# A change to a kernel

A Trainium2 kernel in raw Bass. Each change is traced through the code before it is run; then its result is given, and at the end why.

## The inputs

From the reference program:

~~~python
kernel_name = 'mk_seq_postln_d1_jaxref_r4_790da4'
~~~

The reference program's inputs, by name, type and shape:

~~~text
L0_attn_x: float32 [2, 2048, 256]
L0_attn_norm_w: float32 [256]
L0_attn_norm_b: float32 [256]
L0_attn_in_proj_w: float32 [1024, 256]
L0_attn_conv_w: float32 [512, 1, 4]
L0_attn_conv_b: float32 [512]
L0_attn_x_proj_w: float32 [33, 512]
L0_attn_dt_w: float32 [512, 1]
L0_attn_dt_b: float32 [512]
L0_attn_A_log: float32 [512, 16]
L0_attn_D_skip: float32 [512]
L0_attn_out_proj_w: float32 [256, 512]
L0_ffn_router_w: float32 [256, 8]
L0_ffn_router_b: float32 [8]
L0_ffn_w1: float32 [8, 256, 1024]
L0_ffn_b1: float32 [8, 1024]
L0_ffn_w2: float32 [8, 1024, 256]
L0_ffn_b2: float32 [8, 256]
~~~

## The kernel

This version passes the check below. Parts that the changes do not touch are left out, as marked.

~~~python
from contextlib import ExitStack
import concourse.bass as bass
from concourse import mybir
F32 = mybir.dt.float32
BF16 = mybir.dt.bfloat16
U32 = mybir.dt.uint32
ALU = mybir.AluOpType
ACT = mybir.ActivationFunctionType
P = 128
DIM = 256
DI = 512
DG = DI // P
KD = DIM // P
NST = 16
TAPS = 4
BATCH, SEQ = 2, 2048
TOK = BATCH * SEQ
NT = TOK // P
SEC = 512
QT = SEC // P
NB = NST // QT
STEPS = NB * DG
TPB = SEQ // P
XR = 12
EXPERTS, HID, CAP = 8, 1024, 640
SLOTS = EXPERTS * CAP
ST = CAP // P
HG = HID // P
HALF = CAP // 2
ROW = DIM + 2
EPS = 1e-5
FAR = 1.0e6
LEAD = QT + 2
BACK = LEAD + QT
RT = 10
LAG = 5
FT = 4
SCAN0 = STEPS
U0 = 2 * STEPS
# ... lines 40 to 45 left out
def past(n):
    return n + 1
def build(nc, x, norm_w, norm_b, in_w, conv_w, conv_b, xp_w, dt_w, dt_b, a_log, d_skip, out_w,
          router_w, router_b, w1, b1, w2, b2, out):
    with ExitStack() as ctx:
        scope = [ctx]
        def sb(name, shape, dt=F32):
            return scope[0].enter_context(nc.sbuf_tensor(name, shape, dt))
        def sem(name):
            return ctx.enter_context(nc.semaphore(name))
        b_rows = nc.dram_tensor("b_rows", [NT // QT, NST, SEC], F32, kind="Internal").ap()
        slot_rows = nc.dram_tensor("slot_rows", [SLOTS, ROW], F32, kind="Internal").ap()
        y_rows = nc.dram_tensor("y_rows", [TOK, DIM], F32, kind="Internal").ap()
        banks = ctx.enter_context(nc.psum_tensor("banks", [P, 8, 512], F32))
        hT_ps = [banks[:, 2, :], banks[:, 3, :]]
        front_a, front_b = banks[:, 4, :], banks[:, 5, :]
# ... lines 62 to 104 left out
        sz = sb("sz", [P, RT, DG, P])
# ... lines 106 to 112 left out
        b_bc = sb("b_bc", [P, 2, NB, SEC])
# ... lines 114 to 182 left out
        z_psum = sem("z_psum")
        halo_in = sem("halo_in")
        xi_done = sem("xi_done")
        conv_psum = sem("conv_psum")
        sz_done = sem("sz_done")
        xct_done = sem("xct_done")
        xc_done = sem("xc_done")
        xp_psum = sem("xp_psum")
        xp_done = sem("xp_done")
        b_stored = sem("b_stored")
        b_loaded = sem("b_loaded")
# ... lines 194 to 200 left out
        u_ready = sem("u_ready")
# ... lines 202 to 209 left out
        y_done = sem("y_done")
# ... lines 211 to 218 left out
        y_stored = sem("y_stored")
# ... lines 220 to 261 left out
        out_st = [sem("out_st_even"), sem("out_st_odd")]
        def apart(eng):
            eng.nop(nofuse=True)
        SPANS = {"A": (0, NT),
                 "B": (1, NT + 1),
                 "F": (2, NT + 2),
                 "L": (LEAD - 1, NT + LEAD - 1),
                 "C": (LEAD, NT + LEAD),
                 "E": (LEAD + 1, NT + LEAD + 1),
                 "D": (BACK, NT + BACK),
                 "R": (BACK + 1, NT + BACK + 1)}
        def phases(names):
            ends = sorted({n for s in names for n in SPANS[s]})
            return [(a, b, [s for s in names if SPANS[s][0] <= a and b <= SPANS[s][1]])
                    for a, b in zip(ends, ends[1:])]
        def tcol(t):
            return bass.ds((t % QT) * P, P)
        block = ctx.enter_context(nc.Block())
        @block.sync
        def _(sp):
            def load_expert(e, k):
                sp.dma_start(w1_sb[k][:, :, :], w1[e].rearrange("(k p) n -> p k n", p=P)).then_inc(w_in[k], 16)
                sp.dma_start(w2_sb[k][:, :, :], w2[e].rearrange("(g p) n -> p g n", p=P)).then_inc(w_in[k], 16)
# ... lines 285 to 301 left out
            for first, last, stages in phases("ABLDR"):
                with sp.Fori(first, last) as i:
                    t, b, c1, p, q = i, i - 1, i - LEAD + 1, i - BACK, i - BACK - 1
                    if "A" in stages:
# ... lines 306 to 308 left out
                        sp.dma_start(x_ring[:, (t + 1) % XR, :],
                                     x.rearrange("(t p) d -> t p d", p=P)[(t + 1) % NT, :, :])\
                            .then_inc(x_loaded, 16)
                    if "R" in stages:
                        sp.wait_ge(x1_done, past(q + 1))
                        sp.dma_start(y_rows.rearrange("(t p) d -> t p d", p=P)[q, :, :],
                                     x1_tile[:, :]).then_inc(y_stored, 16)
                    if "B" in stages:
                        sp.wait_ge(xp_done, past(3 * (b + 1)))
                        sp.dma_start(b_rows[b // QT, :, tcol(b)], bt_tile[1:1 + NST, :]).then_inc(b_stored, 16)
                    if "L" in stages:
                        sp.wait_ge(b_stored, 16 * QT * (c1 // QT + 1) + 16)
                        apart(sp)
                        sp.wait_ge(u_ready, STEPS * c1 + U0 - STEPS)
                        sp.dma_start(b_bc[:, c1 % 2, :, :].rearrange("p n t -> p (n t)"),
                                     b_rows.rearrange("s n t -> (s n t)").rearrange("(c r) -> c r", r=NB * SEC)[c1, :]
                                     .partition_broadcast(P)).then_inc(b_loaded, 16)
            sp.wait_ge(scattered, 32 * NT + 16)
            sp.wait_ge(y_stored, 16 * NT + 16)
            for k in range(2):
                sp.dma_start(xg[:, k], slot_rows.rearrange("(e t p) c -> e p t c", p=P, t=ST)[k])\
# ... lines 330 to 345 left out
            for s in range(NT // FT):
                sp.wait_ge(fo_done, FT * (s + 1))
                sp.dma_start(out_v[s], yo[:, s % 2]).then_inc(out_st[s % 2], 16)
                if s + 2 < NT // FT:
                    sp.dma_start(yt[:, s % 2], y_v[s + 2]).then_inc(yt_in[s % 2], 16)
            sp.wait_ge(out_st[0], 16 * (NT // FT // 2))
            sp.wait_ge(out_st[1], 16 * (NT // FT // 2))
        @block.gpsimd
        def _(pool):
# ... lines 355 to 383 left out
            def make_u(c, k):
                j, g = k // DG, k % DG
                if k == 0:
                    pool.wait_ge(dx_done, past(QT * (c // QT) + QT))
                    pool.wait_ge(b_loaded, 16 * (c + 1))
                pool.wait_ge(scans_done, STEPS * c + k - 3 + SCAN0)
                apart(pool)
                pool.tensor_tensor(u[:, k % 4, :], dx[:, (c // QT) % 2, g, :], b_bc[:, c % 2, j, :],
                                   ALU.mult).then_inc(u_ready, 1)
            def make_delta(f, c, scanning):
                pool.wait_ge(sprelu_done, past(f + 1))
                pool.wait_ge(spln_done, f + 1)
                if scanning:
                    pool.wait_ge(scans_done, STEPS * QT * (c // QT) + SCAN0)
                apart(pool)
                pool.tensor_tensor(delta[:, (f // QT) % 2, :, tcol(f)], sp_ln[:, :, :], sp_relu[:, :, :],
                                   ALU.add).then_inc(delta_done, 1)
            def make_dx(f):
                pool.wait_ge(delta_done, past(f + 1))
                pool.wait_ge(xc_done, past(f + 1))
                apart(pool)
                pool.tensor_tensor(dx[:, (f // QT) % 2, :, tcol(f)], delta[:, (f // QT) % 2, :, tcol(f)],
                                   xc[:, f % RT, :, :], ALU.mult).then_inc(dx_done, 1)
            def number_rows(q):
                pool.wait_ge(scattered, 32 * q + 16)
                apart(pool)
                pool.tensor_copy(rows[:, :, DIM + 1], token_no[:, bass.ds(q, 1)].to_broadcast([P, 2]))\
                    .then_inc(ids_done, 1)
            def dispatch(q, k):
                if k == 0:
                    pool.wait_ge(slot_done, q + 1)
                    pool.wait_ge(gate_done, past(q + 1))
                    pool.wait_ge(x1_copied, past(q + 1))
                    pool.wait_ge(ids_done, q + 1)
                apart(pool)
                pool.indirect_dma_start(
                    slot_rows[:, :], bass.IndirectOffsetOnAxis(ap=slot[:, k:k + 1], axis=0),
                    rows[:, k, :], None, bounds_check=SLOTS - 1, oob_is_err=False).then_inc(scattered, 16)
            for first, last, stages in phases("FCR"):
                with pool.Fori(first, last) as i:
                    f, c, q = i - 2, i - LEAD, i - BACK - 1
                    for k in range(STEPS):
                        if "C" in stages:
                            make_u(c, k)
                        if "F" in stages and k == 2:
                            make_delta(f, c, "C" in stages)
                        if "F" in stages and k == 5:
                            make_dx(f)
                        if "R" in stages and k == 8:
                            number_rows(q)
                        if "R" in stages and k in (14, 15):
                            dispatch(q, k - 14)
            pool.wait_ge(scattered, 32 * NT + 16)
            pool.wait_ge(y_stored, 16 * NT + 16)
            pool.dma_start(b2_bc[:, :, :].rearrange("p e d -> p (e d)"),
                           b2.rearrange("e d -> (e d)").partition_broadcast(P)).then_inc(added, 16)
            def add_rows(e, k):
                pool.wait_ge(added, 16 * ST * e + 16)
                pool.sem_inc(landed, 1)
                apart(pool)
                pool.wait_ge(gidx_done, e + 1)
                for t in range(ST):
                    pool.wait_ge(eow_done, past(ST * e + t + 1))
                    apart(pool)
                    pool.indirect_dma_start(
                        y_rows[:, :], bass.IndirectOffsetOnAxis(ap=gidx[:, k, t:t + 1], axis=0), eo_w[:, k, t, :],
                        None, bounds_check=TOK - 1, oob_is_err=False, compute_op=ALU.add).then_inc(added, 16)
# ... lines 451 to 462 left out
        def _(act):
            for count, credit in ((scans_done, SCAN0), (u_ready, U0), (hT_psum, HT0), (acc_done, ACC0),
                                  (carry_saved, CARRY0), (acc_zeroed, ACCZ0), (gelu_done, GEL0), (eob_done, EOB0),
                                  (b_stored, 16), (y_stored, 16)):
                act.sem_inc(count, credit)
            for count in (xc_done, y_done, sz_done, yT_psum, z_psum, conv_psum, xi_done, dx_done, dt_psum, delta_done,
                          gate_done, down_psum, xp_done, pos_done, lg_done, sprelu_done, xgT_done, xnT_psum, o_psum,
                          x1_done, x1_copied, gexp_done, cnt_psum, taken_done, eow_done, landed, r_done, x1T_done,
# ... lines 471 to 479 left out
            def decay(c, k):
                j, g = k // DG, k % DG
                if k == 0:
                    act.wait_ge(delta_done, past(QT * (c // QT) + QT))
                act.wait_ge(scans_done, STEPS * c + k - 3 + SCAN0)
                act.activation(decays[k % 4], delta[:, (c // QT) % 2, g, :], ACT.Exp,
                               scale=nega[:, bass.ds((c % QT) * NB + j, 1), g]).then_inc(decay_ready, 1)
            def clear_acc(p):
                act.wait_ge(acct_done, p + 1)
                act.activation(acc[:, (p // QT) % 2, p % QT, :], zero[:, 0:1].to_broadcast([P, DI]), ACT.Copy)\
                    .then_inc(acc_zeroed, 1)
            def front_inverse_std(t):
                act.wait_ge(mv1_done, t + 1)
                apart(act)
                act.activation(veps[:, 0:1], mv[:, 0, 1:2], ACT.Ln, bias=eps[:, 0:1]).then_inc(veps1_done, 1)
                act.wait_ge(veps1_done, t + 1)
                act.activation(rstd[:, 0:1], veps[:, 0:1], ACT.Exp, scale=-0.5).then_inc(rstd1_done, 1)
            def back_inverse_std(p):
                act.wait_ge(mv2_done, p + 1)
                apart(act)
                act.activation(veps2[:, :], mv2[:, 1:2], ACT.Ln, bias=eps[:, 0:1]).then_inc(veps2_done, 1)
                act.wait_ge(veps2_done, p + 1)
                act.activation(rstd2[:, :], veps2[:, :], ACT.Exp, scale=-0.5).then_inc(rstd2_done, 1)
            def take_xnT(t):
                act.wait_ge(xnT_psum, past(t + 1))
                act.wait_ge(z_psum, past(t))
                for k in range(KD):
                    act.activation(xnT[:, k, :], front_a[:, k * P:(k + 1) * P], ACT.Identity,
                                   bias=nb_sb[:, k:k + 1], scale=nw_sb[:, k:k + 1]).then_inc(xnT_done, 1)
            def take_xi(t):
                act.wait_ge(xi_psum, t + 1)
                act.wait_ge(conv_psum, past(t))
                act.wait_ge(xi_done, past(2 * t))
                act.activation(xi[:, :, 0:TAPS - 1], halo[:, t // TPB, :, :], ACT.Copy).then_inc(halo_in, 1)
                ps = front_b.rearrange("p (g t) -> p g t", g=DG)
                act.activation(xi[:, :, TAPS - 1:], ps, ACT.Copy).then_inc(xi_done, 1)
                act.wait_ge(halo_in, t + 1)
                apart(act)
                act.activation(halo[:, t // TPB, :, :], ps[:, :, P - TAPS + 1:P], ACT.Copy).then_inc(xi_done, 1)
            def take_z_xc(t, back, p):
                act.wait_ge(z_psum, past(t + 1))
                if back:
                    act.wait_ge(y_done, past(p + 1))
                act.activation(sz[:, t % RT, :, :], front_a.rearrange("p (g t) -> p g t", g=DG),
                               ACT.Silu).then_inc(sz_done, 1)
                act.wait_ge(conv_psum, past(t + 1))
                act.wait_ge(xc_done, past(t))
                for g in range(DG):
                    act.activation(xc_tile[:, g, :], front_b[:, g * P:(g + 1) * P], ACT.Silu,
                                   bias=cb_sb[:, g:g + 1]).then_inc(xct_done, 1)
                act.preload_act_table_set("natural_log_exp_and_others")
            def keep_xc(b, back, q):
                act.wait_ge(xct_done, DG * (b + 1))
                if back:
                    act.wait_ge(yT_psum, past(q + 1))
                act.activation(xc[:, b % RT, :, :], xc_tile[:, :, :], ACT.Copy).then_inc(xc_done, 1)
            def take_xp(t):
                act.wait_ge(xp_psum, t + 1)
                act.wait_ge(b_stored, 16 * t + 16)
                act.activation(bt_tile[:, :], front_a[0:1 + NST, 0:P], ACT.Copy).then_inc(xp_done, 1)
                act.wait_ge(dt_psum, past(t))
                act.activation(xp0[0:1, :], front_a[0:1, 0:P], ACT.Copy).then_inc(xp_done, 1)
                act.activation(c_sb[:, (t // QT) % 3, t % QT, :], front_a[:, P:P + NST], ACT.Copy)\
                    .then_inc(xp_done, 1)
            def softplus_part(b, n):
                v = front_b.rearrange("p (g t) -> p g t", g=DG)
                if n == 0:
                    act.wait_ge(dt_psum, past(b + 1))
                    act.wait_ge(delta_done, past(b))
                    act.activation(sp_ln[:, :, :], v, ACT.Abs).then_inc(spabs_done, 1)
                if n == 1:
                    act.activation(sp_relu[:, :, :], v, ACT.Relu).then_inc(sprelu_done, 1)
                if n == 2:
                    act.wait_ge(spabs_done, b + 1)
                    act.activation(sp_ln[:, :, :], sp_ln[:, :, :], ACT.Exp, scale=-1.0).then_inc(spexp_done, 1)
                if n == 3:
                    act.wait_ge(spexp_done, b + 1)
                    act.activation(sp_ln[:, :, :], sp_ln[:, :, :], ACT.Ln, bias=1.0).then_inc(spln_done, 1)
            def fill_rows(q):
                act.wait_ge(x1_done, past(q + 1))
                act.wait_ge(scattered, 32 * q + 16)
                act.activation(rows[:, :, 0:DIM],
                               x1_tile[:, :].rearrange("p (a d) -> p a d", a=1).to_broadcast([P, 2, DIM]), ACT.Copy)\
                    .then_inc(x1_copied, 1)
            def take_x1T(q):
                act.wait_ge(x1T_psum, past(q + 1))
                act.activation(x1T[:, :, :].rearrange("p k t -> p (k t)"), back_a[:, 0:KD * P], ACT.Copy)\
                    .then_inc(x1T_done, 1)
            def gate_exps(p):
                act.wait_ge(negmax_done, p + 1)
                act.wait_ge(gate_done, past(p))
                act.activation(gexp[:, :], logits[:, :], ACT.Exp, bias=negmax[:, 0:1], accum_out=gden[:, 0:1])\
                    .then_inc(gexp_done, 1)
                act.activation(gtop[:, :], top8[:, 0:2], ACT.Exp, bias=negmax[:, 0:1]).then_inc(gexp_done, 1)
# ... lines 574 to 576 left out
            for first, last, stages in phases("ABCDR"):
                with act.Fori(first, last) as i:
                    t, c, p, q = i, i - LEAD, i - BACK, i - BACK - 1
                    for k in range(STEPS):
                        if "C" in stages:
                            decay(c, k)
                        if "B" in stages and k == 0:
                            keep_xc(t - 1, "R" in stages, q)
                        if "R" in stages and k == 3:
                            fill_rows(q)
                        if "R" in stages and k == 4:
                            take_x1T(q)
                        if "A" in stages and k == 6:
                            take_xnT(t)
                        if "R" in stages and k == 8:
                            gate_exps(q)
                        if "A" in stages and k == 9:
                            take_xi(t)
                        if "B" in stages and k == 10:
                            if "C" in stages:
                                act.wait_ge(acc_done, QT * NST * (c // QT) + ACC0)
                            take_xp(t - 1)
                        if "D" in stages and k == 11:
# ... lines 600 to 604 left out
                            softplus_part(t - 1, k - 11)
                        if "A" in stages and k == 14:
                            front_inverse_std(t + 1)
                        if "D" in stages and k == 15:
                            back_inverse_std(p)
                    if "A" in stages:
                        take_z_xc(t, "D" in stages, p)
            def gelu(e, k):
                act.wait_ge(down_psum, past(ST * e))
                for m in range(HG):
                    act.wait_ge(up_psum, HG * e + m + 1)
                    pair = banks[:, 2 * (m % 2):2 * (m % 2) + 2, 0:HALF]
                    act.activation(hid[:, m, :].rearrange("p (a b) -> p a b", a=2), pair, ACT.Gelu,
                                   bias=b1_sb[:, e, m:m + 1]).then_inc(gelu_done, 1)
            act.wait_ge(scattered, 32 * NT + 16)
            with act.Fori(0, EXPERTS // 2) as pair:
                e = 2 * pair
# ... lines 622 to 633 left out
        def _(pe):
            pe.wait_ge(masks_made, 8)
            def state_sums(c, k):
                j, tt = k // DG, k % DG
                if tt == 0:
                    pe.wait_ge(scans_done, STEPS * c + DG * (j + 1) + SCAN0)
                pe.wait_ge(acc_done, STEPS * c + k - 1 + ACC0)
                for g in range(DG):
                    mm = pe.transpose(hT_ps[k % 2][:, g * P:(g + 1) * P], h[:, j % 2, g, tt * P:(tt + 1) * P],
                                      ident[:, :])
                mm.then_inc(hT_psum, 1)
            def x_norm_T(t):
                pe.wait_ge(xn_done, t + 1)
                pe.wait_ge(sz_done, past(t))
                for k in range(KD):
                    mm = pe.transpose(front_a[:, k * P:(k + 1) * P], xn[:, k * P:(k + 1) * P], ident[:, :])
                mm.then_inc(xnT_psum, 1)
            def project_in(half, bank, m):
                for k in range(KD):
                    mm = pe.matmul(bank[:, m * P:(m + 1) * P],
                                   in_sb[:, k, half * DI + m * P:half * DI + (m + 1) * P], xnT[:, k, :],
                                   start=(k == 0), stop=(k == KD - 1))
                return mm
            def convolve(g):
                for j in range(TAPS):
                    mm = pe.matmul(front_b[:, g * P:(g + 1) * P], conv_diag[:, g, j, :], xi[:, g, j:j + P],
                                   start=(j == 0), stop=(j == TAPS - 1))
                return mm
            def project_x(b):
                pe.wait_ge(xnT_done, KD * (b + 1))
                pe.wait_ge(xct_done, DG * (b + 1))
                for g in range(DG):
                    pe.matmul(front_a[0:1 + NST, 0:P], xp_sb[:, g, 0:1 + NST], xc_tile[:, g, :],
                              start=(g == 0), stop=(g == DG - 1))
                for g in range(DG):
                    mm = pe.matmul(front_a[:, P:P + NST], xc_tile[:, g, :], xp_sb[:, g, 1 + NST:],
                                   start=(g == 0), stop=(g == DG - 1))
                mm.then_inc(xp_psum, 1)
            def project_dt(t):
                pe.wait_ge(xp_done, past(3 * (t + 1)))
                for g in range(DG):
                    mm = pe.matmul(front_b[:, g * P:(g + 1) * P], dt_sb[:, g * P:(g + 1) * P], xp0[:, :],
                                   start=True, stop=True)
                mm.then_inc(dt_psum, 1)
            def y_channels(p):
                pe.wait_ge(acct_done, p + 1)
                pe.wait_ge(x1T_done, past(p))
                for g in range(DG):
                    pe.matmul(back_a[:, g * P:(g + 1) * P], acc_tile[:, g * P:(g + 1) * P], ident[:, :],
                              start=True, stop=False)
                    mm = pe.matmul(back_a[:, g * P:(g + 1) * P], skip_diag[:, g, :],
                                   xc[:, p % RT, g, :], start=False, stop=True)
                mm.then_inc(yT_psum, 1)
            def project_out(p, g0, g1):
                for g in range(g0, g1):
                    mm = pe.matmul(back_b[:, 0:DIM], y_tile[:, g, :], out_sb[:, g, :],
                                   start=(g == 0), stop=(g == DG - 1))
                return mm
            def x1_T(p):
                pe.wait_ge(x1_done, past(p + 1))
                for k in range(KD):
                    mm = pe.transpose(back_a[:, k * P:(k + 1) * P], x1_tile[:, k * P:(k + 1) * P], ident[:, :])
                mm.then_inc(x1T_psum, 1)
            def route(p):
                pe.wait_ge(x1T_done, past(p + 1))
                pe.wait_ge(r_done, past(p + 1))
                for k in range(KD):
                    mm = pe.matmul(back_b[:, 0:EXPERTS], x1T[:, k, :], rw_sb[:, k, :],
                                   start=(k == 0), stop=(k == KD - 1))
                mm.then_inc(lg_psum, 1)
            def count(p):
                pe.wait_ge(mask_done, p + 1)
                pe.matmul(back_b[:, 0:EXPERTS], upper_b[:, :], mask_b[:, :], start=True, stop=True)
                pe.matmul(back_b[:, EXPERTS:2 * EXPERTS], ones_b[:, :], mask_b[:, :], start=True, stop=True)\
                    .then_inc(cnt_psum, 1)
            for first, last, stages in phases("ABCDR"):
                with pe.Fori(first, last) as i:
                    t, b, c, p, q = i, i - 1, i - LEAD, i - BACK, i - BACK - 1
                    for k in range(STEPS):
                        if "C" in stages:
                            state_sums(c, k)
                        if "A" in stages and k == 0:
                            x_norm_T(t)
                        if "A" in stages and k == 1:
                            pe.wait_ge(xnT_done, KD * (t + 1))
                            if "B" in stages:
                                pe.wait_ge(xct_done, DG * t)
# ... lines 721 to 726 left out
                            project_in(0, front_b, 3).then_inc(xi_psum, 1)
                        if "D" in stages and k == 3:
                            y_channels(p)
                        if "R" in stages and k == 4:
                            count(q)
                        if "B" in stages and k == 4:
                            if "A" in stages:
# ... lines 734 to 736 left out
                            if "A" in stages:
                                pe.wait_ge(xi_done, past(2 * (t + 1)))
                            project_dt(b)
                        if "D" in stages and k == 6:
                            pe.wait_ge(y_done, past(p + 1))
                            pe.wait_ge(pos_done, past(2 * p))
                            project_out(p, 0, 2)
                        if "D" in stages and k == 7:
                            project_out(p, 2, DG).then_inc(o_psum, 1)
                        if "A" in stages and k == 8:
                            pe.wait_ge(xi_done, past(2 * (t + 1)))
# ... lines 748 to 756 left out
                        if "A" in stages and k == 9:
                            convolve(2)
                            convolve(3).then_inc(conv_psum, 1)
                        if "A" in stages and k == 10:
                            if "B" in stages:
# ... lines 762 to 764 left out
                        if "A" in stages and k == 11:
                            project_in(1, front_a, 2)
                            project_in(1, front_a, 3).then_inc(z_psum, 1)
                        if "D" in stages and k == 13:
                            x1_T(p)
                        if "D" in stages and k == 15:
                            route(p)
            def gathered_T(e, k, kd):
                if kd == 0:
                    pe.wait_ge(xg_in[k], 8 * (e - k) + 16)
                pe.wait_ge(xgT_done, past(KD * e + kd))
                for t in range(ST):
                    mm = pe.transpose(banks[:, 6:8, :].rearrange("p a b -> p (a b)")[:, t * P:(t + 1) * P],
                                      xg[:, k, t, kd * P:(kd + 1) * P], ident[:, :])
                mm.then_inc(xgT_psum, 1)
            def expert(e, k, following):
# ... lines 781 to 793 left out
                for t in range(ST):
# ... lines 795 to 798 left out
                    mm.then_inc(down_psum, 1)
            pe.wait_ge(scattered, 32 * NT + 16)
            gathered_T(0, 0, 0)
            gathered_T(0, 0, 1)
# ... lines 803 to 809 left out
        def _(dve):
            def scan_step(c, k):
                j, g = k // DG, k % DG
                if g == 0:
                    dve.wait_ge(hT_psum, DG * (NB * c + j) - 4 + HT0)
                    dve.wait_ge(carry_saved, NB * c + j - 1 + CARRY0)
                dve.wait_ge(u_ready, STEPS * c + k + 1 + U0)
                dve.wait_ge(decay_ready, STEPS * c + k + 1)
                dve.tensor_tensor_scan(h[:, j % 2, g, :], decays[k % 4], u[:, k % 4, :],
                                       carry[:, c // TPB, bass.ds((c % QT) * NB + j, 1), g],
                                       ALU.mult, ALU.add).then_inc(scans_done, 1)
            def save_carry(c, j):
                dve.wait_ge(scans_done, STEPS * c + DG * (j + 1) + SCAN0)
                apart(dve)
                dve.tensor_copy(carry[:, c // TPB, bass.ds((c % QT) * NB + j, 1), :]
                                .rearrange("p a g -> p (a g)"), h[:, j % 2, :, SEC - 1])\
                    .then_inc(carry_saved, 1)
            def add_state(c, k):
                j, tt = k // DG, k % DG
                n = STEPS * c + k
                if k == 0:
                    dve.wait_ge(acc_zeroed, QT * (c // QT) - QT + ACCZ0)
                    dve.wait_ge(xp_done, past(3 * QT * (c // QT) + 3 * QT))
                dve.wait_ge(hT_psum, n + 1 + HT0)
                dve.wait_ge(acc_done, n - 3 + ACC0)
                a = acc[:, (c // QT) % 2, tt, :]
                dve.scalar_tensor_tensor(out=a, in0=hT_ps[tt % 2],
                                         scalar=c_sb[:, (c // QT) % 3, tt, bass.ds((c % QT) * NB + j, 1)],
                                         in1=a, op0=ALU.mult, op1=ALU.add).then_inc(acc_done, 1)
            def take_acc(p):
                dve.wait_ge(acc_done, QT * NST * (p // QT) + QT * NST + ACC0)
                dve.wait_ge(yT_psum, past(p))
                apart(dve)
                dve.tensor_copy(acc_tile[:, :], acc[:, (p // QT) % 2, p % QT, :]).then_inc(acct_done, 1)
            def front_stats(t):
                dve.wait_ge(x_loaded, 16 * (t + 1))
                dve.bn_stats(stat[:, 0, :], x_ring[:, t % XR, :]).then_inc(st1_done, 1)
            def front_mean(t):
                dve.wait_ge(st1_done, t + 1)
                apart(dve)
                dve.bn_aggr(mv[:, 0, :], stat[:, 0, :]).then_inc(mv1_done, 1)
            def front_norm(t):
                dve.wait_ge(rstd1_done, t + 1)
                dve.wait_ge(xnT_psum, past(t))
                dve.tensor_scalar(xn[:, :], x_ring[:, t % XR, :], mv[:, 0, 0:1], rstd[:, 0:1],
                                  ALU.subtract, ALU.mult).then_inc(xn_done, 1)
            def gate_y(p):
                dve.wait_ge(yT_psum, past(p + 1))
                dve.wait_ge(o_psum, past(p))
                dve.tensor_tensor(y_tile[:, :, :], back_a.rearrange("p (g t) -> p g t", g=DG),
                                  sz[:, p % RT, :, :], ALU.mult).then_inc(y_done, 1)
            def residual(p):
                dve.wait_ge(o_psum, past(p + 1))
                dve.wait_ge(x1_done, past(p))
                dve.scalar_tensor_tensor(out=r_tile[:, :], in0=x_ring[:, p % XR, :], scalar=2.0,
                                         in1=back_b[:, 0:DIM], op0=ALU.mult, op1=ALU.add)\
                    .then_inc(r_done, 1)
            def residual_stats(p):
                dve.wait_ge(r_done, past(p + 1))
                dve.bn_stats(stat2[:, :], r_tile[:, :]).then_inc(st2_done, 1)
            def residual_mean(p):
                dve.wait_ge(st2_done, p + 1)
                apart(dve)
                dve.bn_aggr(mv2[:, :], stat2[:, :]).then_inc(mv2_done, 1)
            def norm_x1(p):
                dve.wait_ge(rstd2_done, p + 1)
                dve.wait_ge(y_stored, 16 * p + 16)
                dve.wait_ge(x1_copied, past(p))
                dve.wait_ge(x1T_psum, past(p))
                dve.tensor_scalar(x1_tile[:, :], r_tile[:, :], mv2[:, 0:1], rstd2[:, 0:1],
                                  ALU.subtract, ALU.mult).then_inc(x1_done, 1)
            def choose(q, part):
                if part == 0:
                    dve.wait_ge(lg_psum, q + 1)
                    dve.wait_ge(gexp_done, past(2 * q))
                    dve.tensor_tensor(logits[:, :], back_b[:, 0:EXPERTS], rb_sb[:, :], ALU.add)\
                        .then_inc(lg_done, 1)
                if part == 1:
                    dve.wait_ge(lg_done, past(q + 1))
                    apart(dve)
                    dve.max(top8[:, :], logits[:, :]).then_inc(top_done, 1)
                if part == 2:
                    dve.wait_ge(top_done, q + 1)
                    apart(dve)
                    dve.max_index(idx8[:, :], top8[:, :], logits[:, :]).then_inc(idx_done, 1)
                    dve.tensor_scalar(negmax[:, :], top8[:, 0:1], -1.0, None, ALU.mult).then_inc(negmax_done, 1)
                if part == 3:
                    dve.wait_ge(idx_done, q + 1)
                    dve.tensor_copy(idxf[:, :], idx8[:, 0:2]).then_inc(idxf_done, 1)
                if part == 4:
                    dve.wait_ge(idxf_done, q + 1)
                    for k in range(2):
                        dve.tensor_scalar(choice[:, k, :], iota8[:, :], idxf[:, k:k + 1], None, ALU.is_equal)\
                            .then_inc(choice_done, 1)
                if part == 5:
                    dve.wait_ge(choice_done, 2 * (q + 1))
                    dve.wait_ge(cnt_psum, past(q))
                    dve.tensor_tensor(mask_b[:, :], choice[:, 0, :], choice[:, 1, :], ALU.add)\
                        .then_inc(mask_done, 1)
            def gate_weights(q, part):
                if part == 0:
                    dve.wait_ge(gexp_done, past(2 * q + 2))
                    dve.reciprocal(grec[:, :], gden[:, :]).then_inc(grec_done, 1)
                if part == 1:
                    dve.wait_ge(grec_done, q + 1)
                    dve.wait_ge(scattered, 32 * q + 16)
                    dve.tensor_scalar(rows[:, :, DIM], gtop[:, :], grec[:, 0:1], None, ALU.mult)\
                        .then_inc(gate_done, 1)
            def place(q, part):
                if part == 0:
                    dve.wait_ge(cnt_psum, past(q + 1))
                    dve.wait_ge(taken_done, past(q))
                    dve.tensor_tensor(pos[:, :], back_b[:, 0:EXPERTS], taken[:, :], ALU.add)\
                        .then_inc(pos_done, 1)
                if part == 1:
                    dve.wait_ge(pos_done, past(2 * q + 1))
                    dve.tensor_tensor(taken[:, :], back_b[:, EXPERTS:2 * EXPERTS], taken[:, :], ALU.add)\
                        .then_inc(pos_done, 1)
                if part == 2:
                    dve.wait_ge(pos_done, past(2 * q + 2))
                    dve.tensor_tensor(pick[:, :, :], choice[:, :, :],
                                      pos[:, :].rearrange("p (a e) -> p a e", a=1).to_broadcast([P, 2, EXPERTS]),
                                      ALU.mult).then_inc(taken_done, 1)
                if part == 3:
                    dve.wait_ge(taken_done, past(q + 1))
                    dve.tensor_reduce(posk[:, :], pick[:, :, :], mybir.AxisListType.X, ALU.add)\
                        .then_inc(pick_done, 1)
                if part == 4:
                    dve.wait_ge(pick_done, q + 1)
                    dve.scalar_tensor_tensor(out=slotf[:, :], in0=idxf[:, :], scalar=float(CAP), in1=posk[:, :],
                                             op0=ALU.mult, op1=ALU.add).then_inc(slotf_done, 1)
                    dve.tensor_scalar(over[:, :], posk[:, :], float(CAP), FAR, ALU.is_ge, ALU.mult)\
                        .then_inc(over_done, 1)
                if part == 5:
                    dve.wait_ge(slotf_done, q + 1)
                    dve.wait_ge(over_done, q + 1)
                    dve.wait_ge(scattered, 32 * q + 16)
                    dve.tensor_tensor(slot[:, :], slotf[:, :], over[:, :], ALU.add).then_inc(slot_done, 1)
# ... lines 948 to 963 left out
            for first, last, stages in phases("ACEDR"):
                with dve.Fori(first, last) as i:
                    t, c, p, q = i, i - LEAD, i - BACK, i - BACK - 1
                    for k in range(STEPS):
                        if "C" in stages:
                            scan_step(c, k)
                        if "R" in stages and k == 0:
                            norm_x1(q)
                        if "A" in stages and k == 1:
                            front_norm(t)
                        if "R" in stages and k in (5, 6, 7):
                            choose(q, 2 * (k - 5))
                        if "D" in stages and k == 5:
                            take_acc(p)
                        if "D" in stages and k == 9:
                            gate_y(p)
                        if "R" in stages and k in (10, 11, 12):
                            place(q, 2 * k - 19)
                        if "R" in stages and k == 13:
                            gate_weights(q, 1)
                        if "A" in stages and k == 11:
                            front_stats(t + 1)
                        if "D" in stages and k == 13:
                            residual_stats(p)
                        if "E" in stages and k < LAG:
                            add_state(c - 1, k + STEPS - LAG)
                        if "C" in stages and k >= LAG:
                            add_state(c, k - LAG)
                        if "E" in stages and k == 0:
                            save_carry(c - 1, NB - 1)
                        if "C" in stages and k >= DG and k % DG == 0:
                            save_carry(c, k // DG - 1)
                        if "R" in stages and k in (5, 6, 7):
                            choose(q, 2 * (k - 5) + 1)
                        if "R" in stages and k in (9, 10, 11):
                            place(q, 2 * (k - 9))
                        if "R" in stages and k == 12:
                            gate_weights(q, 0)
                        if "A" in stages and k == 11:
                            front_mean(t + 1)
                        if "D" in stages and k == 12:
                            residual(p)
                        if "D" in stages and k == 13:
                            residual_mean(p)
            def take_gathered(e, k):
                dve.wait_ge(xg_in[k], 8 * (e - k) + 16)
                dve.wait_ge(landed, past(e))
                dve.tensor_copy(gidx[:, k, :], xg[:, k, :, ROW - 1]).then_inc(gidx_done, 1)
                for kd in range(KD):
                    dve.wait_ge(xgT_psum, KD * e + kd + 1)
                    dve.tensor_copy(xgT[:, k, kd, :],
                                    banks[:, 6:8, :].rearrange("p a b -> p (a b)")[:, 0:CAP])\
                        .then_inc(xgT_done, 1)
            def weigh(e, k, following):
                if following:
                    take_gathered(e + 1, 1 - k)
                dve.wait_ge(landed, past(e))
                dve.wait_ge(eow_done, past(ST * e))
                for t in range(ST):
                    dve.wait_ge(down_psum, past(ST * e + t + 1))
                    dve.tensor_tensor(eo[:, t, :], banks[:, 4 + (ST * k + t) % 2, 0:DIM], b2_bc[:, e, :],
                                      ALU.add).then_inc(eob_done, 1)
                    dve.wait_ge(eob_done, ST * e + t + 1 + EOB0)
                    dve.tensor_scalar(eo_w[:, k, t, :], eo[:, t, :], xg[:, k, t, DIM:DIM + 1], None, ALU.mult)\
                        .then_inc(eow_done, 1)
# ... lines 1029 to 1052 left out
_INS = ["x", "norm_w", "norm_b", "in_proj_w", "conv_w", "conv_b", "x_proj_w", "dt_w", "dt_b", "A_log", "D_skip",
        "out_proj_w", "router_w", "router_b", "w1", "b1", "w2", "b2"]
def kernel(**inputs):
# ... lines 1056 to 1061 left out
    for name in _INS:
# ... lines 1063 to 1076 left out
        args.append(nc.dram_tensor(f"in_{name}_dram", a.shape, _mybir.dt.from_np(a.dtype), kind="ExternalInput").ap())
    out = nc.dram_tensor("out_0_dram", (TOK, DIM), F32, kind="ExternalOutput").ap()
# ... lines 1079 to 1082 left out
~~~

## The check

Each version is built for the chip and then run in the instruction-level simulator with its race detector on. The run must end, and the outputs must be finite and agree with the reference within bounds. A version can fail by a data race, a semaphore race, a deadlock, NaN or inf, wrong values, a read of memory that it has not written, or a refusal by the build. The simulator fills memory that was never written with NaN and refuses most reads of bytes that still belong to an earlier tile.

## Change 1, to the kernel above

~~~diff
--- before.py
+++ after.py
@@ -269,7 +269,8 @@
                  "C": (LEAD, NT + LEAD),
                  "E": (LEAD + 1, NT + LEAD + 1),
                  "D": (BACK, NT + BACK),
-                 "R": (BACK + 1, NT + BACK + 1)}
+                 "R": (BACK + 1, NT + BACK + 1),
+                 "S": (BACK + 2, NT + BACK + 2)}
         def phases(names):
             ends = sorted({n for s in names for n in SPANS[s]})
             return [(a, b, [s for s in names if SPANS[s][0] <= a and b <= SPANS[s][1]])
@@ -309,6 +310,14 @@
                         sp.dma_start(x_ring[:, (t + 1) % XR, :],
                                      x.rearrange("(t p) d -> t p d", p=P)[(t + 1) % NT, :, :])\
                             .then_inc(x_loaded, 16)
+                    if "L" in stages:
+                        sp.wait_ge(b_stored, 16 * QT * (c1 // QT + 1) + 16)
+                        apart(sp)
+                        sp.wait_ge(b_loaded, 16 * c1 + 16)
+                        sp.wait_ge(u_ready, STEPS * c1 + U0 - STEPS)
+                        sp.dma_start(b_bc[:, c1 % 2, :, :].rearrange("p n t -> p (n t)"),
+                                     b_rows.rearrange("s n t -> (s n t)").rearrange("(c r) -> c r", r=NB * SEC)[c1, :]
+                                     .partition_broadcast(P)).then_inc(b_loaded, 16)
                     if "R" in stages:
                         sp.wait_ge(x1_done, past(q + 1))
                         sp.dma_start(y_rows.rearrange("(t p) d -> t p d", p=P)[q, :, :],
@@ -316,13 +325,6 @@
                     if "B" in stages:
                         sp.wait_ge(xp_done, past(3 * (b + 1)))
                         sp.dma_start(b_rows[b // QT, :, tcol(b)], bt_tile[1:1 + NST, :]).then_inc(b_stored, 16)
-                    if "L" in stages:
-                        sp.wait_ge(b_stored, 16 * QT * (c1 // QT + 1) + 16)
-                        apart(sp)
-                        sp.wait_ge(u_ready, STEPS * c1 + U0 - STEPS)
-                        sp.dma_start(b_bc[:, c1 % 2, :, :].rearrange("p n t -> p (n t)"),
-                                     b_rows.rearrange("s n t -> (s n t)").rearrange("(c r) -> c r", r=NB * SEC)[c1, :]
-                                     .partition_broadcast(P)).then_inc(b_loaded, 16)
             sp.wait_ge(scattered, 32 * NT + 16)
             sp.wait_ge(y_stored, 16 * NT + 16)
             for k in range(2):
@@ -385,7 +387,7 @@
                 j, g = k // DG, k % DG
                 if k == 0:
                     pool.wait_ge(dx_done, past(QT * (c // QT) + QT))
-                    pool.wait_ge(b_loaded, 16 * (c + 1))
+                    pool.wait_ge(b_loaded, 16 * (c + 1) + 16)
                 pool.wait_ge(scans_done, STEPS * c + k - 3 + SCAN0)
                 apart(pool)
                 pool.tensor_tensor(u[:, k % 4, :], dx[:, (c // QT) % 2, g, :], b_bc[:, c % 2, j, :],
@@ -419,20 +421,20 @@
                 pool.indirect_dma_start(
                     slot_rows[:, :], bass.IndirectOffsetOnAxis(ap=slot[:, k:k + 1], axis=0),
                     rows[:, k, :], None, bounds_check=SLOTS - 1, oob_is_err=False).then_inc(scattered, 16)
-            for first, last, stages in phases("FCR"):
+            for first, last, stages in phases("FCRS"):
                 with pool.Fori(first, last) as i:
                     f, c, q = i - 2, i - LEAD, i - BACK - 1
                     for k in range(STEPS):
                         if "C" in stages:
                             make_u(c, k)
-                        if "F" in stages and k == 2:
+                        if "S" in stages and k in (0, 1):
+                            dispatch(q - 1, k)
+                        if "F" in stages and k == 3:
                             make_delta(f, c, "C" in stages)
-                        if "F" in stages and k == 5:
+                        if "F" in stages and k == 6:
                             make_dx(f)
                         if "R" in stages and k == 8:
                             number_rows(q)
-                        if "R" in stages and k in (14, 15):
-                            dispatch(q, k - 14)
             pool.wait_ge(scattered, 32 * NT + 16)
             pool.wait_ge(y_stored, 16 * NT + 16)
             pool.dma_start(b2_bc[:, :, :].rearrange("p e d -> p (e d)"),
@@ -463,7 +465,7 @@
         def _(act):
             for count, credit in ((scans_done, SCAN0), (u_ready, U0), (hT_psum, HT0), (acc_done, ACC0),
                                   (carry_saved, CARRY0), (acc_zeroed, ACCZ0), (gelu_done, GEL0), (eob_done, EOB0),
-                                  (b_stored, 16), (y_stored, 16)):
+                                  (b_stored, 16), (y_stored, 16), (b_loaded, 16)):
                 act.sem_inc(count, credit)
             for count in (xc_done, y_done, sz_done, yT_psum, z_psum, conv_psum, xi_done, dx_done, dt_psum, delta_done,
                           gate_done, down_psum, xp_done, pos_done, lg_done, sprelu_done, xgT_done, xnT_psum, o_psum,
@@ -516,14 +518,14 @@
                 act.wait_ge(halo_in, t + 1)
                 apart(act)
                 act.activation(halo[:, t // TPB, :, :], ps[:, :, P - TAPS + 1:P], ACT.Copy).then_inc(xi_done, 1)
-            def take_z_xc(t, back, p):
-                act.wait_ge(z_psum, past(t + 1))
+            def take_z_xc(b, back, q):
+                act.wait_ge(z_psum, past(b + 1))
                 if back:
-                    act.wait_ge(y_done, past(p + 1))
-                act.activation(sz[:, t % RT, :, :], front_a.rearrange("p (g t) -> p g t", g=DG),
+                    act.wait_ge(y_done, past(q + 1))
+                act.activation(sz[:, b % RT, :, :], front_a.rearrange("p (g t) -> p g t", g=DG),
                                ACT.Silu).then_inc(sz_done, 1)
-                act.wait_ge(conv_psum, past(t + 1))
-                act.wait_ge(xc_done, past(t))
+                act.wait_ge(conv_psum, past(b + 1))
+                act.wait_ge(xc_done, past(b))
                 for g in range(DG):
                     act.activation(xc_tile[:, g, :], front_b[:, g * P:(g + 1) * P], ACT.Silu,
                                    bias=cb_sb[:, g:g + 1]).then_inc(xct_done, 1)
@@ -580,15 +582,19 @@
                     for k in range(STEPS):
                         if "C" in stages:
                             decay(c, k)
-                        if "B" in stages and k == 0:
+                        if "R" in stages and k == 2:
+                            back_inverse_std(q)
+                        if "B" in stages and k == 3:
+                            take_z_xc(t - 1, "R" in stages, q)
+                        if "B" in stages and k == 4:
                             keep_xc(t - 1, "R" in stages, q)
-                        if "R" in stages and k == 3:
-                            fill_rows(q)
                         if "R" in stages and k == 4:
                             take_x1T(q)
+                        if "R" in stages and k == 5:
+                            fill_rows(q)
                         if "A" in stages and k == 6:
                             take_xnT(t)
-                        if "R" in stages and k == 8:
+                        if "R" in stages and k == 9:
                             gate_exps(q)
                         if "A" in stages and k == 9:
                             take_xi(t)
@@ -605,10 +611,6 @@
                             softplus_part(t - 1, k - 11)
                         if "A" in stages and k == 14:
                             front_inverse_std(t + 1)
-                        if "D" in stages and k == 15:
-                            back_inverse_std(p)
-                    if "A" in stages:
-                        take_z_xc(t, "D" in stages, p)
             def gelu(e, k):
                 act.wait_ge(down_psum, past(ST * e))
                 for m in range(HG):
@@ -714,6 +716,8 @@
                             state_sums(c, k)
                         if "A" in stages and k == 0:
                             x_norm_T(t)
+                        if "R" in stages and k == 0:
+                            route(q)
                         if "A" in stages and k == 1:
                             pe.wait_ge(xnT_done, KD * (t + 1))
                             if "B" in stages:
@@ -727,7 +731,7 @@
                             project_in(0, front_b, 3).then_inc(xi_psum, 1)
                         if "D" in stages and k == 3:
                             y_channels(p)
-                        if "R" in stages and k == 4:
+                        if "R" in stages and k == 5:
                             count(q)
                         if "B" in stages and k == 4:
                             if "A" in stages:
@@ -737,11 +741,11 @@
                             if "A" in stages:
                                 pe.wait_ge(xi_done, past(2 * (t + 1)))
                             project_dt(b)
-                        if "D" in stages and k == 6:
+                        if "D" in stages and k == 7:
                             pe.wait_ge(y_done, past(p + 1))
                             pe.wait_ge(pos_done, past(2 * p))
                             project_out(p, 0, 2)
-                        if "D" in stages and k == 7:
+                        if "D" in stages and k == 8:
                             project_out(p, 2, DG).then_inc(o_psum, 1)
                         if "A" in stages and k == 8:
                             pe.wait_ge(xi_done, past(2 * (t + 1)))
@@ -767,8 +771,6 @@
                             project_in(1, front_a, 3).then_inc(z_psum, 1)
                         if "D" in stages and k == 13:
                             x1_T(p)
-                        if "D" in stages and k == 15:
-                            route(p)
             def gathered_T(e, k, kd):
                 if kd == 0:
                     pe.wait_ge(xg_in[k], 8 * (e - k) + 16)
@@ -967,23 +969,23 @@
                     for k in range(STEPS):
                         if "C" in stages:
                             scan_step(c, k)
-                        if "R" in stages and k == 0:
+                        if "R" in stages and k == 1:
                             norm_x1(q)
                         if "A" in stages and k == 1:
                             front_norm(t)
-                        if "R" in stages and k in (5, 6, 7):
-                            choose(q, 2 * (k - 5))
                         if "D" in stages and k == 5:
                             take_acc(p)
+                        if "R" in stages and k in (6, 7, 8):
+                            choose(q, 2 * (k - 6))
                         if "D" in stages and k == 9:
                             gate_y(p)
                         if "R" in stages and k in (10, 11, 12):
-                            place(q, 2 * k - 19)
-                        if "R" in stages and k == 13:
-                            gate_weights(q, 1)
+                            place(q, 2 * (k - 10))
                         if "A" in stages and k == 11:
                             front_stats(t + 1)
-                        if "D" in stages and k == 13:
+                        if "R" in stages and k == 13:
+                            gate_weights(q, 0)
+                        if "D" in stages and k == 14:
                             residual_stats(p)
                         if "E" in stages and k < LAG:
                             add_state(c - 1, k + STEPS - LAG)
@@ -993,17 +995,17 @@
                             save_carry(c - 1, NB - 1)
                         if "C" in stages and k >= DG and k % DG == 0:
                             save_carry(c, k // DG - 1)
-                        if "R" in stages and k in (5, 6, 7):
-                            choose(q, 2 * (k - 5) + 1)
-                        if "R" in stages and k in (9, 10, 11):
-                            place(q, 2 * (k - 9))
-                        if "R" in stages and k == 12:
-                            gate_weights(q, 0)
+                        if "R" in stages and k in (6, 7, 8):
+                            choose(q, 2 * (k - 6) + 1)
+                        if "R" in stages and k in (10, 11, 12):
+                            place(q, 2 * (k - 10) + 1)
                         if "A" in stages and k == 11:
                             front_mean(t + 1)
-                        if "D" in stages and k == 12:
+                        if "R" in stages and k == 13:
+                            gate_weights(q, 1)
+                        if "D" in stages and k == 13:
                             residual(p)
-                        if "D" in stages and k == 13:
+                        if "D" in stages and k == 14:
                             residual_mean(p)
             def take_gathered(e, k):
                 dve.wait_ge(xg_in[k], 8 * (e - k) + 16)
~~~

### Trace

1. Hunks in order.
   - SPANS gains "S" (12, 44).
   - SP: the L block (b_bc load) moves before R and B, and gains `sp.wait_ge(b_loaded, 16 * c1 + 16)`.
   - Pool: make_u waits b_loaded 16 higher. dispatch moves to S, k 0 and 1, with q-1. make_delta goes to k 3 and make_dx to k 6.
   - ACT: credit (b_loaded, 16). take_z_xc becomes (t-1) at k 3, keep_xc k 4, fill_rows k 5, gate_exps k 9, back_inverse_std(q) k 2. These touch sz, xc_tile, xc, rows, rstd2, front_a and front_b.
   - PE: route(q) at k 0, count k 5, project_out k 7 and 8 (back_b).
   - DVE: norm_x1 k 1, choose 6-8, place 10-12 in pairs, gate_weights 13, residual 13, its stats and mean 14.

2. b_loaded values. Load 0 waits for 16, met by ACT's credit alone because no load precedes it. make_u(0,0) waits for 32, which needs both the credit and load 0. Load 1 waits for 32, so load 0 has landed. In general load c1 waits for loads 0..c1-1, and only one load is in flight. Pool's wait of 16(c+1)+16 can be met early by a later load's partial increments only if two fly together, and the added wait stops that. Last, c1=31: 512, then make_u waits 528. Counts agree.

3. Does the earlier L read b_rows too soon? c1=i-5. For c1=0 (i=5) it needs 64+16: stores 0..3, the last at SP iteration 4. For c1=4 (i=9) it needs stores 0..7, the last at iteration 8. All are issued before L. b_bc[c1%2] is overwritten after `sp.wait_ge(u_ready, STEPS * c1 + U0 - STEPS)`: 16(c1-1) products beyond the credit, so c1-2 is finished. That work sits in Pool iteration i-1, which needs nothing from SP iteration i. No cycle arises there.

4. S bounds. i=12 gives dispatch(0) and i=43 gives dispatch(31); the total is 32*32+16, as the final waits want. dispatch(q-1) waits slot_done, gate_done, x1_copied and ids_done, all from iteration i-1 (DVE k 12 and 13, ACT k 5, Pool k 8). Could rows or slot be overwritten before the delayed scatter reads them? fill_rows(q), number_rows(q), gate_weights(q,1) and place(q,5) each wait `scattered, 32 * q + 16`, which covers dispatches 0..q-1 in full. The two scatters of one q go together but every wait counts both. dispatch(q) cannot begin until those writers have finished, so the value is unambiguous. ACT k 5 waits on Pool k 1, which needs only the earlier iteration.

5. take_z_xc(b), i=b+1. It reads front_a after z_psum of b (PE i-1, k 11) and front_b after conv_psum (PE i-1, k 9). The next front_a writer is x_norm_T(t), behind `sz_done, past(t)`, meaning t sz writes: take_z_xc(t-1) included. That is ACT k 3, which depends on nothing in PE iteration t except hT progress. The next front_b writer, project_in at k 1, waits xct_done DG*t. At i=32 there is no A; project_x(31) waits xct_done 128, whose last increment follows the sz read in ACT's strict FIFO. xc_tile's former reader project_x(b-1) precedes conv(b) on PE, whose matmuls complete in order.

6. sz slot reuse: b=10 is at i=11, R is active, q=0, and the wait is y_done past(1). b=9 uses slot 9 for the first time and needs no wait. b=31 (i=32) waits for q=21. xc[b%10] waits yT_psum past(q+1), the same q. make_dx(f) needs xc_done past(f+1), produced one iteration earlier.

7. Is there a cycle around x1? PE iteration p+10 at k 13, x1_T(p), waits for norm_x1(p), which is now DVE iteration p+11 k 1. Before it DVE has scan_step(c,0), needing hT through index 11 of the prior c, and add_state(c-1,11), also index 11; then scan_step(c,1). PE k 13 has passed those. norm_x1 waits rstd2_done from ACT k 2; decay(c,2) needs scans through 16c-1, done. mv2_done comes from DVE k 14 of the prior iteration. y_stored for q-1 is the SP store of the prior iteration. scan_step(c,1) needs make_u(c,1), behind dispatch(q-1,0), which has no dependence on PE k 13. It advances.

8. route(q) at PE k 0 waits x1T_done (ACT k 4). ACT k 4 needs scan 16c+1, take_z_xc and keep_xc from finished work, and x1T_psum from step 7. DVE gets past k 5 only after state_sums(c,0), issued before route. No loop.

9. count at PE k 5 waits mask_done from late DVE k 8. DVE k 8 needs hT 16c+4 for its scan and index 3 for add_state, both before PE k 5. Its decay(c,8) comes before gate_exps at ACT k 9, and take_xnT is fed by PE k 0. Closed.

10. PE k 7 waits y_done (DVE k 9) and pos_done past(2p)=both place parts of q, in DVE k 10. In that trip place(q,0) needs cnt_psum (PE k 5) and add_state(c,5) needs PE k 5. ACT k 10 needs xp_psum and negmax (DVE k 7). project_dt's k is left out, but its visible wait reaches only ACT k 10 and its xi_done ACT k 9. Then DVE k 11 uses state sum 6, k 12 uses 7, and k 13 uses 8 plus o_psum from PE k 8. PE k 8 needs scans 16c+12 and acc 16c+7, both at DVE k 11. It fits.

11. back_b hazards. route(q) writes after r_done of q; the earlier counts were read by DVE before that. count follows the logits read through mask_done. project_out follows both pos reads. Between its halves only hT transposes are visible, none in back_b.

12. Reordered DVE pairs: place 0/1, 2/3, 4/5 and gate_weights 0/1 run in part order, each with its own wait. residual at late k 13 precedes residual_stats at early k 14, then the mean. gden is protected by gate_done past(q). rstd2(q) is rewritten after mv2_done q+1, hence after norm_x1(q-1). In ACT, `preload_act_table_set` still follows the Silus; the Ln at k 2 precedes them.

13. make_delta k 3 and make_dx k 6: the sections for c=4m need f=4m+3, at Pool iteration c+5, before make_u(c,0). softplus at ACT k 12 waits delta of b-1=f, Pool k 3. Tail: SP, ACT and PE wait the full scattered count, now reached at i=43, with no dependence back.

14. The x_ring reload wait (lines 306-308) is left out; residual stays within the same iteration, one before the reload of that slot. Nothing printed fails. The riskiest access is the delayed scatter reading rows and slot, closed by the waits `scattered, 32 * q + 16`; next is front_a held over an iteration, closed by `pe.wait_ge(sz_done, past(t))`. The forecast is a pass.

Verdict before the run: it passes the check (chance of passing: 85 in 100).

### Result

The version passed the check.

## Why change 1 passed

A near version failed with a semaphore race:

~~~text
SemaphoreRace: SP (I-162) increments semaphore 128:b_loaded from 16 to 32 and is not ordered after Pool (I-7308)'s wait for it >= 16, which can be met by SP (I-162) (incremented it to 16) and also by this update: on hardware the wait may pass after either.
~~~

From that version to this one:

~~~diff
--- before.py
+++ after.py
@@ -314,4 +314,5 @@
                         sp.wait_ge(b_stored, 16 * QT * (c1 // QT + 1) + 16)
                         apart(sp)
+                        sp.wait_ge(b_loaded, 16 * c1 + 16)
                         sp.wait_ge(u_ready, STEPS * c1 + U0 - STEPS)
                         sp.dma_start(b_bc[:, c1 % 2, :, :].rearrange("p n t -> p (n t)"),
@@ -387,5 +388,5 @@
                 if k == 0:
                     pool.wait_ge(dx_done, past(QT * (c // QT) + QT))
-                    pool.wait_ge(b_loaded, 16 * (c + 1))
+                    pool.wait_ge(b_loaded, 16 * (c + 1) + 16)
                 pool.wait_ge(scans_done, STEPS * c + k - 3 + SCAN0)
                 apart(pool)
@@ -465,5 +466,5 @@
             for count, credit in ((scans_done, SCAN0), (u_ready, U0), (hT_psum, HT0), (acc_done, ACC0),
                                   (carry_saved, CARRY0), (acc_zeroed, ACCZ0), (gelu_done, GEL0), (eob_done, EOB0),
-                                  (b_stored, 16), (y_stored, 16)):
+                                  (b_stored, 16), (y_stored, 16), (b_loaded, 16)):
                 act.sem_inc(count, credit)
             for count in (xc_done, y_done, sz_done, yT_psum, z_psum, conv_psum, xi_done, dx_done, dt_psum, delta_done,
~~~

The delicate place is `b_loaded`, one semaphore for both `b_bc` slots. Before the change the load stood after the B block. In SP's trip 6, B waited for `xp_done` of b=5; `take_xp(5)` follows `decay(0, 10)` on ACT, which waits for 7 scans of section step 0. Those scans need products that Pool makes only after its `b_loaded` wait, so load 1 came later.

Moving L ahead of B loses that order. For c1=1, `u_ready, STEPS * c1 + U0 - STEPS` asks only for `U0`, ACT's credit. Load 1 can then fly beside load 0. That fits the near version's message: SP (I-162) takes `b_loaded` from 16 to 32 unordered after Pool (I-7308)'s wait for 16.

Here `sp.wait_ge(b_loaded, 16 * c1 + 16)` holds load 1 until 32. With the credit of 16, that is load 0 complete, which already satisfies Pool's `16 * (c + 1) + 16` at c=0. Later increments cannot be what meets it. The same line keeps one load in flight at every trip.

The deciding rule is that an increment which a wait does not count, and by which it can also be met, must be ordered after that wait or after the increments that it counts. The skill page on DMA gives the chip's reason: two DMAs in flight on one semaphore can fill the count early. Neither version was run on a chip.

The trace in hindsight. The forecast was right. Step 2 decided it: "only if two fly together, and the added wait stops that", with 32 at c=0 and 512 and 528 at the last load, all of which recount. It did not name what the move removed, the order through B's `xp_done` wait, and step 14 ranked the scatter and `front_a` above this semaphore. Step 10 left `project_dt`'s place open and step 14 the `x_ring` reload wait, both on left-out lines; the pass settles these for the simulator only.

To carry over. When a DMA on a shared completion semaphore moves ahead of another block's waits, check whether those waits were what ordered it after the consumer's earlier wait or after the increments which that wait counts, and whether a credit alone meets the waits that remain on the first trips.
